# Reordered and split input loading at start-up, with the bias decomposition moved to GpSimd

A Trainium2 kernel in raw Bass, reviewed for correctness before it was run.

## The reference

~~~python
import numpy as np
import jax
import jax.numpy as jnp
def _softmax(x, axis=-1):
    return jax.nn.softmax(x, axis=axis)
def _gelu(x):
    return jax.nn.gelu(x, approximate=True)
def _silu(x):
    return jax.nn.silu(x)
def _sigmoid(x):
    return jax.nn.sigmoid(x)
def _layernorm(x, axis=-1, eps=1e-05):
    m = jnp.mean(x, axis=axis, keepdims=True)
    v = jnp.var(x, axis=axis, keepdims=True)
    return (x - m) / jnp.sqrt(v + eps)
def _scatter_add(tgt, idx, src, axis=0):
    return tgt.at[idx].add(src)
def _segment_sum(src, seg, n):
    return jax.ops.segment_sum(src, seg, n)
kernel_name = 'mk_cond_resid_d2_seqx_r2_609f6d'
def setup_inputs(seed: int=0):
    np.random.seed(seed)
    _w = jnp.asarray
    def _rec_inputs():
        import jax
        import jax.numpy as jnp
        _rk = jax.random.key(seed)
        x = -0.000125 + 0.9999 * jax.random.normal(jax.random.fold_in(_rk, 1), (2, 2048, 512), jnp.float32)
        _lenS = 2048 - jax.random.randint(jax.random.fold_in(_rk, 7), (2,), 0, max(1, 2048 // 4) + 1, jnp.int32)
        _lenS2 = 2048 - jax.random.randint(jax.random.fold_in(_rk, 8), (2,), 0, max(1, 2048 // 4) + 1, jnp.int32)
        cond_1024 = -0.00493535 + 1.00056 * jax.random.normal(jax.random.fold_in(_rk, 11), (2, 512), jnp.float32)
        return (x, cond_1024)
    x, cond_1024 = _rec_inputs()
    def _L0_cond_setup():
        import jax, jax.numpy as jnp
        import numpy as np
        N, T, D, H = (64, 256, 512, 512)
        key = jax.random.key(seed)
        k1, k2, k3, k4 = jax.random.split(key, 4)
        x = jax.random.normal(k1, (N, T, D), dtype=jnp.float32)
        h0 = jax.random.normal(k2, (N, H), dtype=jnp.float32)
        Wx = jax.random.normal(k3, (D, H), dtype=jnp.float32) / np.sqrt(D)
        Wh = jax.random.normal(k4, (H, H), dtype=jnp.float32) / np.sqrt(H)
        b = jnp.zeros((H,), dtype=jnp.float32)
        return {'x': x, 'h0': h0, 'Wx': Wx, 'Wh': Wh, 'b': b}
    _L0_cond_all = _L0_cond_setup()
    _L0_cond_in = {k: v for k, v in _L0_cond_all.items() if k in ('Wx', 'Wh', 'b')}
    del _L0_cond_all
    def _L1_cond_setup():
        import jax, jax.numpy as jnp
        import numpy as np
        N, T, D, H = (64, 256, 512, 512)
        key = jax.random.key(seed)
        k1, k2, k3, k4 = jax.random.split(key, 4)
        x = jax.random.normal(k1, (N, T, D), dtype=jnp.float32)
        h0 = jax.random.normal(k2, (N, H), dtype=jnp.float32)
        Wx = jax.random.normal(k3, (D, H), dtype=jnp.float32) / np.sqrt(D)
        Wh = jax.random.normal(k4, (H, H), dtype=jnp.float32) / np.sqrt(H)
        b = jnp.zeros((H,), dtype=jnp.float32)
        return {'x': x, 'h0': h0, 'Wx': Wx, 'Wh': Wh, 'b': b}
    _L1_cond_all = _L1_cond_setup()
    _L1_cond_in = {k: v for k, v in _L1_cond_all.items() if k in ('Wx', 'Wh', 'b')}
    del _L1_cond_all
    return {'x': x, 'cond_1024': cond_1024, 'L0_cond_Wx': _L0_cond_in['Wx'], 'L0_cond_Wh': _L0_cond_in['Wh'], 'L0_cond_b': _L0_cond_in['b'], 'L1_cond_Wx': _L1_cond_in['Wx'], 'L1_cond_Wh': _L1_cond_in['Wh'], 'L1_cond_b': _L1_cond_in['b']}
def reference(x, cond_1024, L0_cond_Wx, L0_cond_Wh, L0_cond_b, L1_cond_Wx, L1_cond_Wh, L1_cond_b):
    import jax
    import jax.numpy as jnp
    def _L0_cond_ref(x, h0, Wx, Wh, b):
        import jax, jax.numpy as jnp
        import numpy as np
        N, T, D, H = (64, 256, 512, 512)
        xW = jnp.einsum('ntd,dh->nth', x, Wx) + b
        xW_t = jnp.swapaxes(xW, 0, 1)
        def step(prev_h, xw):
            next_h = jnp.tanh(prev_h @ Wh + xw)
            return (next_h, next_h)
        _, h_t = jax.lax.scan(step, h0, xW_t)
        return jnp.swapaxes(h_t, 0, 1)
    def _L1_cond_ref(x, h0, Wx, Wh, b):
        import jax, jax.numpy as jnp
        import numpy as np
        N, T, D, H = (64, 256, 512, 512)
        xw = jnp.einsum('ntd,dh->nth', x, Wx) + b
        def step(prev_h, xw_t):
            next_h = jnp.tanh(prev_h @ Wh + xw_t)
            return (next_h, next_h)
        _, hs = jax.lax.scan(step, h0, jnp.swapaxes(xw, 0, 1))
        return jnp.swapaxes(hs, 0, 1)
    x = x + _L0_cond_ref(x, cond_1024, L0_cond_Wx, L0_cond_Wh, L0_cond_b)
    x = x + _L1_cond_ref(x, cond_1024, L1_cond_Wx, L1_cond_Wh, L1_cond_b)
    return x
_drawn_inputs = setup_inputs
def setup_inputs(seed=0):
    import zlib
    import numpy as np
    out = dict(_drawn_inputs(seed))
    spreads = {'L0_cond_b': (0.0, 0.1), 'L1_cond_b': (0.0, 0.1)}
    factors = {'cond_1024': 3.199}
    for name, (base, spread) in spreads.items():
        noise = np.random.default_rng([zlib.crc32(name.encode()), seed]).standard_normal(out[name].shape)
        drawn = base * np.exp(spread * noise) if base else spread * noise
        out[name] = jnp.asarray(drawn.astype(out[name].dtype))
    for name, factor in factors.items():
        out[name] = (out[name] * factor).astype(out[name].dtype)
    return out
~~~

## The kernel before

This version passed the check below.

~~~python
import concourse.bass as bass
from concourse import mybir
from contextlib import ExitStack
def residual_rnn_pair(nc, x_t, cond_t, wx0, wh0, b0, wx1, wh1, b1, out_t):
    fp32 = mybir.dt.float32
    fp16 = mybir.dt.float16
    ALU = mybir.AluOpType
    ACT = mybir.ActivationFunctionType
    AX = mybir.AxisListType
    P = 128
    D = wx0.shape[0]
    M = D // P
    B = cond_t.shape[1] // M
    U = 16
    CW = M * U * B
    C = x_t.shape[1] // CW
    S = 2
    HI, LO = 0, 1
    NW = 32
    H = 2
    MH = M // H
    L = (0, 1)
    WSCALE = 4096.0
    BPARTS = 3
    STORES = [32, 32, 32, 16, 8, 4, 2, 1, 1]
    assert sum(STORES) == C
    B_STEPS = 3 * BPARTS - 1
    wx, wh, bias = (wx0, wx1), (wh0, wh1), (b0, b1)
    with ExitStack() as ctx:
        def sb(name, shape, dt):
            return ctx.enter_context(nc.sbuf_tensor(name, shape, dt))
        def sem(name):
            return ctx.enter_context(nc.semaphore(name))
        def per_layer(make, name, *args):
            return [make(f"{name}{l}", *args) for l in L]
        X = sb("X", [P, C * CW], fp32)
        cond = sb("cond", [P, M * B], fp32)
        w_f32 = {(kind, l): sb(f"w_f32_{kind}{l}", [P, M, D], fp32) for l in L for kind in ("x", "h")}
        w_part = {(kind, l): sb(f"w_part_{kind}{l}", [P, M, S, D], fp16) for l in L for kind in ("x", "h")}
        b_f32 = per_layer(sb, "b_f32_", [P, P], fp32)
        b_rest = per_layer(sb, "b_rest_", [P, P], fp32)
        b_tmp = per_layer(sb, "b_tmp_", [P, P], fp16)
        b_part = per_layer(sb, "b_part_", [P, P], fp16)
        b_select = sb("b_select", [P, M, U, B], fp16)
        x_part = per_layer(sb, "x_part_", [P, M, U, S, B], fp16)
        h_wide = per_layer(sb, "h_wide_", [P, M, NW], fp16)
        h_part = [h[:, :, 0:S * B].rearrange("p m (s b) -> p m s b", s=S) for h in h_wide]
        h_chunk = per_layer(sb, "h_chunk_", [P, M, U, B], fp32)
        z_sum = per_layer(sb, "z_sum_", [P, M, B], fp32)
        Z = [[ctx.enter_context(nc.psum_tensor(f"Z{l}_{h}", [P, 512], fp32)) for h in range(H)] for l in L]
        z_chunk = [[z[:, 0:MH * U * S * B].rearrange("p (m u s b) -> p m u s b", m=MH, u=U, s=S) for z in zs]
                   for zs in Z]
        cond_loaded = sem("cond_loaded")
        x_first_loaded = sem("x_first_loaded")
        x_rest_loaded = sem("x_rest_loaded")
        b_loaded = per_layer(sem, "b_loaded_")
        wx_loaded = per_layer(sem, "wx_loaded_")
        wh_loaded = per_layer(sem, "wh_loaded_")
        zeroed = sem("zeroed")
        select_step = sem("select_step")
        wx_hi = per_layer(sem, "wx_hi_")
        wh_hi = per_layer(sem, "wh_hi_")
        wx_ready = per_layer(sem, "wx_ready_")
        wh_ready = per_layer(sem, "wh_ready_")
        b_step = sem("b_step")
        h0_hi = sem("h0_hi")
        x_hi = per_layer(sem, "x_hi_")
        x_ready = sem("x_ready")
        proj_done = per_layer(sem, "proj_done_")
        z_ready = per_layer(sem, "z_ready_")
        sum_ready = per_layer(sem, "sum_ready_")
        tanh_done = per_layer(sem, "tanh_done_")
        h_ready = per_layer(sem, "h_ready_")
        h_used = per_layer(sem, "h_used_")
        pool_waited = sem("pool_waited")
        stored = sem("stored")
        def half(h):
            return slice(h * MH, (h + 1) * MH)
        def halves(c, u, h):
            return c * (H * U) + (H * u + h + 1)
        def x_splits(l, c):
            return 2 * c + 3 * l if l or not isinstance(c, int) or c else 1
        block = ctx.enter_context(nc.Block())
        FIRST = 2 * CW
        @block.sync
        def _(sp):
            sp.dma_start(w_f32["x", 0][:, :, :], wx0.rearrange("(k p) n -> p k n", p=P)).then_inc(wx_loaded[0], 16)
            sp.dma_start(w_f32["h", 0][:, :, :], wh0.rearrange("(k p) n -> p k n", p=P)).then_inc(wh_loaded[0], 16)
            sp.wait_ge(zeroed, 1)
            for l in L:
                for part in range(BPARTS):
                    sp.dma_start(b_f32[l][32 * part:32 * part + M, :],
                                 bias[l].rearrange("(m p) -> m p", p=P)).then_inc(b_loaded[l], 16)
            sp.dma_start(w_f32["x", 1][:, :, :], wx1.rearrange("(k p) n -> p k n", p=P)).then_inc(wx_loaded[1], 16)
            sp.dma_start(w_f32["h", 1][:, :, :], wh1.rearrange("(k p) n -> p k n", p=P)).then_inc(wh_loaded[1], 16)
            sp.dma_start(X[:, FIRST:], x_t[:, FIRST:]).then_inc(x_rest_loaded, 16)
            c = 0
            for n in STORES:
                sp.wait_ge(h_used[1], c + n)
                sp.dma_start(out_t[:, c * CW:(c + n) * CW], X[:, c * CW:(c + n) * CW]).then_inc(stored, 16)
                c += n
            sp.wait_ge(stored, 16 * len(STORES))
        @block.gpsimd
        def _(pool):
            nc.gpsimd.memset(b_select[:, :, :, :], 0.0).then_inc(select_step, 1)
            for part in range(BPARTS):
                pool.wait_ge(select_step, part + 1)
                nc.gpsimd.affine_select(out=b_select[:, :, :, :], in_=b_select[:, :, :, :], compare_op=ALU.not_equal,
                                        fill=WSCALE, base=-32 * part, pattern=[[-1, M], [0, U], [0, B]],
                                        channel_multiplier=1).then_inc(select_step, 1)
            def chunk(c):
                return X[:, bass.ds(c * CW, CW)].rearrange("p (m u b) -> p m u b", m=M, u=U)
            def wait_apart(what, value):
                pool.wait_ge(what, value)
                pool.sem_inc(pool_waited, 1)
            def split_x(l, c):
                nc.gpsimd.tensor_copy(x_part[l][:, :, :, HI, :], chunk(c)).then_inc(x_hi[l], 1)
                wait_apart(x_hi[l], c + 1)
                nc.gpsimd.tensor_tensor(x_part[l][:, :, :, LO, :], chunk(c), x_part[l][:, :, :, HI, :],
                                        ALU.subtract).then_inc(x_ready, 1)
            def add_states(l, c):
                nc.gpsimd.tensor_tensor(chunk(c), chunk(c), h_chunk[l][:, :, :, :], ALU.add).then_inc(h_used[l], 1)
            def turn(c, split0=True, layer0=True, layer1=True):
                if split0:
                    wait_apart(proj_done[0], c + 1)
                    split_x(0, c + 1)
                if layer0:
                    wait_apart(tanh_done[0], c * (H * U) + H * U)
                    add_states(0, c)
                    if not isinstance(c, int) or c >= 1:
                        wait_apart(proj_done[1], c)
                    wait_apart(h_used[0], c + 1)
                    split_x(1, c)
                if layer1:
                    wait_apart(tanh_done[1], c * (H * U))
                    add_states(1, c - 1)
            pool.wait_ge(x_first_loaded, 16)
            split_x(0, 0)
            turn(0, layer1=False)
            pool.wait_ge(x_rest_loaded, 16)
            with pool.Fori(1, C - 1) as c:
                turn(c)
            turn(C - 1, split0=False)
            turn(C, split0=False, layer0=False)
        @block.scalar
        def _(act):
            act.dma_start(X[:, 0:FIRST], x_t[:, 0:FIRST]).then_inc(x_first_loaded, 16)
            act.dma_start(cond[:, :], cond_t).then_inc(cond_loaded, 16)
            for l in L:
                for kind, loaded, done in (("x", wx_loaded, wx_hi), ("h", wh_loaded, wh_hi)):
                    act.wait_ge(loaded[l], 16)
                    for h in range(H):
                        nc.scalar.activation(w_part[kind, l][:, half(h), HI, :], w_f32[kind, l][:, half(h), :],
                                             ACT.Copy, scale=WSCALE).then_inc(done[l], 1)
            def step(l, c, u):
                if u == 0 and (not isinstance(c, int) or c >= 1):
                    act.wait_ge(h_used[l], c)
                for h in range(H):
                    act.wait_ge(sum_ready[l], halves(c, u, h))
                    nc.scalar.activation(h_part[l][:, half(h), HI, :], z_sum[l][:, half(h), :], ACT.Tanh,
                                         scale=1.0 / WSCALE)
                    nc.scalar.activation(h_chunk[l][:, half(h), u, :], z_sum[l][:, half(h), :], ACT.Tanh,
                                         scale=1.0 / WSCALE).then_inc(tanh_done[l], 1)
            for u in range(U):
                step(0, 0, u)
            with act.Fori(1, C) as c:
                for u in range(U):
                    step(0, c, u)
                    step(1, c - 1, u)
            for u in range(U):
                step(1, C - 1, u)
        @block.vector
        def _(dve):
            for l in L:
                nc.vector.memset(b_f32[l][:, :], 0.0)
                nc.vector.memset(b_part[l][:, :], 0.0)
                last = nc.vector.memset(h_wide[l][:, :, :], 0.0)
            last.then_inc(zeroed, 1)
            dve.wait_ge(cond_loaded, 16)
            dve.wait_ge(zeroed, 1)
            start = cond[:, :].rearrange("p (m b) -> p m b", m=M)
            for l in L:
                nc.vector.tensor_copy(h_part[l][:, :, HI, :], start).then_inc(h0_hi, 1)
            for l in L:
                dve.wait_ge(h0_hi, l + 1)
                for h in range(H):
                    nc.vector.tensor_tensor(h_part[l][:, half(h), LO, :], start[:, half(h), :],
                                            h_part[l][:, half(h), HI, :], ALU.subtract).then_inc(h_ready[l], 1)
            def split_bias(l):
                step = l * B_STEPS
                dve.wait_ge(b_loaded[l], 16 * BPARTS)
                rest = b_f32[l]
                for part in range(BPARTS):
                    nc.vector.tensor_copy(b_tmp[l][:, :], rest[:, :]).then_inc(b_step, 1)
                    step += 1
                    dve.wait_ge(b_step, step)
                    rows = slice(32 * part, 32 * part + M)
                    nc.vector.tensor_copy(b_part[l][rows, :], b_tmp[l][rows, :]).then_inc(b_step, 1)
                    step += 1
                    if part < BPARTS - 1:
                        nc.vector.tensor_tensor(b_rest[l][:, :], rest[:, :], b_tmp[l][:, :],
                                                ALU.subtract).then_inc(b_step, 1)
                        step += 1
                        dve.wait_ge(b_step, step)
                        rest = b_rest[l]
                assert step == (l + 1) * B_STEPS
            def split_weights(kind, l, hi, done):
                for h in range(H):
                    dve.wait_ge(hi[l], h + 1)
                    nc.vector.scalar_tensor_tensor(
                        out=w_part[kind, l][:, half(h), LO, :], in0=w_f32[kind, l][:, half(h), :], scalar=WSCALE,
                        in1=w_part[kind, l][:, half(h), HI, :], op0=ALU.mult, op1=ALU.subtract).then_inc(done[l], 1)
            split_weights("x", 0, wx_hi, wx_ready)
            split_bias(0)
            split_weights("h", 0, wh_hi, wh_ready)
            split_bias(1)
            split_weights("x", 1, wx_hi, wx_ready)
            split_weights("h", 1, wh_hi, wh_ready)
            registers = [[dve.alloc_register(f"due_{n}_{h}") for h in range(H)] for n in range(2)]
            def counts(n, c, u):
                values = [halves(c, u, h) for h in range(H)]
                if isinstance(c, int):
                    return values
                for register, value in zip(registers[n % 2], values):
                    dve.reg_mov(register, value)
                return [dve.snap(register) for register in registers[n % 2]]
            def steps(order):
                order = list(order)
                due = counts(0, *order[0][1:])
                for n, (l, c, u) in enumerate(order):
                    now = due
                    for h in range(H):
                        dve.wait_ge(z_ready[l], now[h])
                        nc.vector.tensor_reduce(z_sum[l][:, half(h), :],
                                                z_chunk[l][h][:, :, u, :, :].rearrange("p m s b -> p m b s"),
                                                AX.X, ALU.add).then_inc(sum_ready[l], 1)
                    if n + 1 < len(order):
                        due = counts(n + 1, *order[n + 1][1:])
                    for h in range(H):
                        dve.wait_ge(tanh_done[l], now[h])
                        nc.vector.tensor_tensor(h_part[l][:, half(h), LO, :], h_chunk[l][:, half(h), u, :],
                                                h_part[l][:, half(h), HI, :],
                                                ALU.subtract).then_inc(h_ready[l], 1)
            steps((0, 0, u) for u in range(U))
            with dve.Fori(1, C) as c:
                steps((l, c - l, u) for u in range(U) for l in L)
            steps((1, C - 1, u) for u in range(U))
        @block.tensor
        def _(pe):
            def project(l, c):
                for h in range(H):
                    nc.tensor.matmul(z_chunk[l][h][:, :, :, HI, :], b_part[l][:, :], b_select[:, half(h), :, :],
                                     start=True, stop=False, skip_group_check=True)
                    for m in range(MH):
                        mm = h * MH + m
                        for k in range(M):
                            for w in range(S):
                                last = nc.tensor.matmul(
                                    Z[l][h][:, m * U * S * B:(m + 1) * U * S * B],
                                    w_part["x", l][:, k, w, mm * P:(mm + 1) * P],
                                    x_part[l][:, k, :, :, :].rearrange("p u s b -> p (u s b)"),
                                    start=False, stop=False, skip_group_check=True)
                last.then_inc(proj_done[l], 1)
            def step(l, c, u, before_second=lambda: None):
                for hk in range(H):
                    for h in range(H):
                        if hk == 0:
                            pe.wait_ge(h_ready[l], halves(c, u, h))
                        for m in range(MH):
                            mm = h * MH + m
                            at = (m * U + u) * S * B
                            if hk == H - 1 and mm == 0:
                                before_second()
                            for k in range(hk * MH, (hk + 1) * MH):
                                for w in range(S):
                                    last = nc.tensor.matmul(
                                        Z[l][h][:, at:at + NW], w_part["h", l][:, k, w, mm * P:(mm + 1) * P],
                                        h_wide[l][:, k, :], start=False, stop=True, skip_group_check=True)
                        if hk == H - 1:
                            last.then_inc(z_ready[l], 1)
            pe.wait_ge(select_step, 1 + BPARTS)
            pe.wait_ge(b_step, B_STEPS)
            pe.wait_ge(wx_ready[0], H)
            pe.wait_ge(x_ready, x_splits(0, 0))
            project(0, 0)
            pe.wait_ge(wh_ready[0], H)
            for u in range(U):
                step(0, 0, u)
            pe.wait_ge(b_step, 2 * B_STEPS)
            pe.wait_ge(wx_ready[1], H)
            pe.wait_ge(wh_ready[1], H)
            pe.wait_ge(x_ready, x_splits(0, 1))
            pe.wait_ge(sum_ready[0], H * U)
            with pe.Fori(1, C) as c:
                project(0, c)
                step(0, c, 0)
                pe.wait_ge(x_ready, x_splits(1, c - 1))
                pe.wait_ge(h_ready[1], (c - 1) * (H * U) + H)
                project(1, c - 1)
                step(1, c - 1, 0)
                for u in range(1, U - 1):
                    step(0, c, u)
                    step(1, c - 1, u)
                step(0, c, U - 1)
                def await_next():
                    pe.wait_ge(x_ready, x_splits(0, c + 1))
                    pe.wait_ge(sum_ready[0], (c + 1) * (H * U))
                step(1, c - 1, U - 1, before_second=await_next)
            pe.wait_ge(x_ready, x_splits(1, C - 1) - 1)
            pe.wait_ge(h_ready[1], (C - 1) * (H * U) + H)
            project(1, C - 1)
            for u in range(U):
                step(1, C - 1, u)
def kernel(x, cond_1024, L0_cond_Wx, L0_cond_Wh, L0_cond_b, L1_cond_Wx, L1_cond_Wh, L1_cond_b):
    import numpy as np
    import concourse.bacc as bacc
    from concourse.bass_utils import run_bass_kernel_spmd
    P, U = 128, 16
    x, cond = np.asarray(x), np.asarray(cond_1024)
    B, T, D = x.shape
    M, C = D // P, T // U
    x_t = x.reshape(B, C, U, M, P).transpose(4, 1, 3, 2, 0).reshape(P, -1)
    cond_t = cond.reshape(B, M, P).transpose(2, 1, 0).reshape(P, -1)
    arrays = {"x_t": x_t, "cond_t": cond_t, "wx0": L0_cond_Wx, "wh0": L0_cond_Wh, "b0": L0_cond_b,
              "wx1": L1_cond_Wx, "wh1": L1_cond_Wh, "b1": L1_cond_b}
    arrays = {name: np.ascontiguousarray(a) for name, a in arrays.items()}
    nc = bacc.Bacc("TRN2", target_bir_lowering=False, num_devices=1)
    ins = [nc.dram_tensor(name, a.shape, mybir.dt.from_np(a.dtype), kind="ExternalInput").ap()
           for name, a in arrays.items()]
    out_t = nc.dram_tensor("out_t", x_t.shape, mybir.dt.float32, kind="ExternalOutput").ap()
    residual_rnn_pair(nc, *ins, out_t)
    r = run_bass_kernel_spmd(nc, [arrays], core_ids=[0])
    got = r.results[0]["out_t"]
    return np.ascontiguousarray(got.reshape(P, C, M, U, B).transpose(4, 1, 3, 2, 0).reshape(B, T, D))
~~~

## The change

The change shortens the time before the first matmul of the two-layer residual RNN. Each weight matrix now arrives as two half-size DMAs, so ScalarE and VectorE can start on the first half while the second is still on its way. All start-up loads are issued from the sync queue in the order in which they are needed. The three-way fp16 split of the biases moves from VectorE to GpSimd, leaving VectorE free for the weight residuals and the initial state.

~~~diff
--- before.py
+++ after.py
@@ -83,17 +83,25 @@
         block = ctx.enter_context(nc.Block())
         FIRST = 2 * CW
         @block.sync
         def _(sp):
-            sp.dma_start(w_f32["x", 0][:, :, :], wx0.rearrange("(k p) n -> p k n", p=P)).then_inc(wx_loaded[0], 16)
-            sp.dma_start(w_f32["h", 0][:, :, :], wh0.rearrange("(k p) n -> p k n", p=P)).then_inc(wh_loaded[0], 16)
-            sp.wait_ge(zeroed, 1)
-            for l in L:
+            def load_weights(kind, l, w, loaded):
+                for h in range(H):
+                    sp.dma_start(w_f32[kind, l][:, half(h), :],
+                                 w[l].rearrange("(k p) n -> p k n", p=P)[:, half(h), :]).then_inc(loaded[l], 16)
+            def load_bias(l):
                 for part in range(BPARTS):
                     sp.dma_start(b_f32[l][32 * part:32 * part + M, :],
                                  bias[l].rearrange("(m p) -> m p", p=P)).then_inc(b_loaded[l], 16)
-            sp.dma_start(w_f32["x", 1][:, :, :], wx1.rearrange("(k p) n -> p k n", p=P)).then_inc(wx_loaded[1], 16)
-            sp.dma_start(w_f32["h", 1][:, :, :], wh1.rearrange("(k p) n -> p k n", p=P)).then_inc(wh_loaded[1], 16)
+            load_weights("x", 0, wx, wx_loaded)
+            sp.dma_start(X[:, 0:FIRST], x_t[:, 0:FIRST]).then_inc(x_first_loaded, 16)
+            sp.wait_ge(zeroed, 1)
+            load_bias(0)
+            sp.dma_start(cond[:, :], cond_t).then_inc(cond_loaded, 16)
+            load_weights("h", 0, wh, wh_loaded)
+            load_bias(1)
+            load_weights("x", 1, wx, wx_loaded)
+            load_weights("h", 1, wh, wh_loaded)
             sp.dma_start(X[:, FIRST:], x_t[:, FIRST:]).then_inc(x_rest_loaded, 16)
             c = 0
             for n in STORES:
                 sp.wait_ge(h_used[1], c + n)
@@ -107,8 +115,26 @@
                 pool.wait_ge(select_step, part + 1)
                 nc.gpsimd.affine_select(out=b_select[:, :, :, :], in_=b_select[:, :, :, :], compare_op=ALU.not_equal,
                                         fill=WSCALE, base=-32 * part, pattern=[[-1, M], [0, U], [0, B]],
                                         channel_multiplier=1).then_inc(select_step, 1)
+            def split_bias(l):
+                step = l * B_STEPS
+                pool.wait_ge(b_loaded[l], 16 * BPARTS)
+                rest = b_f32[l]
+                for part in range(BPARTS):
+                    nc.gpsimd.tensor_copy(b_tmp[l][:, :], rest[:, :]).then_inc(b_step, 1)
+                    step += 1
+                    pool.wait_ge(b_step, step)
+                    rows = slice(32 * part, 32 * part + M)
+                    nc.gpsimd.tensor_copy(b_part[l][rows, :], b_tmp[l][rows, :]).then_inc(b_step, 1)
+                    step += 1
+                    if part < BPARTS - 1:
+                        nc.gpsimd.tensor_tensor(b_rest[l][:, :], rest[:, :], b_tmp[l][:, :],
+                                                ALU.subtract).then_inc(b_step, 1)
+                        step += 1
+                        pool.wait_ge(b_step, step)
+                        rest = b_rest[l]
+                assert step == (l + 1) * B_STEPS
             def chunk(c):
                 return X[:, bass.ds(c * CW, CW)].rearrange("p (m u b) -> p m u b", m=M, u=U)
             def wait_apart(what, value):
                 pool.wait_ge(what, value)
@@ -135,22 +161,22 @@
                     wait_apart(tanh_done[1], c * (H * U))
                     add_states(1, c - 1)
             pool.wait_ge(x_first_loaded, 16)
             split_x(0, 0)
+            split_bias(0)
+            split_bias(1)
             turn(0, layer1=False)
             pool.wait_ge(x_rest_loaded, 16)
             with pool.Fori(1, C - 1) as c:
                 turn(c)
             turn(C - 1, split0=False)
             turn(C, split0=False, layer0=False)
         @block.scalar
         def _(act):
-            act.dma_start(X[:, 0:FIRST], x_t[:, 0:FIRST]).then_inc(x_first_loaded, 16)
-            act.dma_start(cond[:, :], cond_t).then_inc(cond_loaded, 16)
             for l in L:
                 for kind, loaded, done in (("x", wx_loaded, wx_hi), ("h", wh_loaded, wh_hi)):
-                    act.wait_ge(loaded[l], 16)
                     for h in range(H):
+                        act.wait_ge(loaded[l], 16 * (h + 1))
                         nc.scalar.activation(w_part[kind, l][:, half(h), HI, :], w_f32[kind, l][:, half(h), :],
                                              ACT.Copy, scale=WSCALE).then_inc(done[l], 1)
             def step(l, c, u):
                 if u == 0 and (not isinstance(c, int) or c >= 1):
@@ -175,8 +201,15 @@
                 nc.vector.memset(b_f32[l][:, :], 0.0)
                 nc.vector.memset(b_part[l][:, :], 0.0)
                 last = nc.vector.memset(h_wide[l][:, :, :], 0.0)
             last.then_inc(zeroed, 1)
+            def split_weights(kind, l, hi, done):
+                for h in range(H):
+                    dve.wait_ge(hi[l], h + 1)
+                    nc.vector.scalar_tensor_tensor(
+                        out=w_part[kind, l][:, half(h), LO, :], in0=w_f32[kind, l][:, half(h), :], scalar=WSCALE,
+                        in1=w_part[kind, l][:, half(h), HI, :], op0=ALU.mult, op1=ALU.subtract).then_inc(done[l], 1)
+            split_weights("x", 0, wx_hi, wx_ready)
             dve.wait_ge(cond_loaded, 16)
             dve.wait_ge(zeroed, 1)
             start = cond[:, :].rearrange("p (m b) -> p m b", m=M)
             for l in L:
@@ -185,36 +218,9 @@
                 dve.wait_ge(h0_hi, l + 1)
                 for h in range(H):
                     nc.vector.tensor_tensor(h_part[l][:, half(h), LO, :], start[:, half(h), :],
                                             h_part[l][:, half(h), HI, :], ALU.subtract).then_inc(h_ready[l], 1)
-            def split_bias(l):
-                step = l * B_STEPS
-                dve.wait_ge(b_loaded[l], 16 * BPARTS)
-                rest = b_f32[l]
-                for part in range(BPARTS):
-                    nc.vector.tensor_copy(b_tmp[l][:, :], rest[:, :]).then_inc(b_step, 1)
-                    step += 1
-                    dve.wait_ge(b_step, step)
-                    rows = slice(32 * part, 32 * part + M)
-                    nc.vector.tensor_copy(b_part[l][rows, :], b_tmp[l][rows, :]).then_inc(b_step, 1)
-                    step += 1
-                    if part < BPARTS - 1:
-                        nc.vector.tensor_tensor(b_rest[l][:, :], rest[:, :], b_tmp[l][:, :],
-                                                ALU.subtract).then_inc(b_step, 1)
-                        step += 1
-                        dve.wait_ge(b_step, step)
-                        rest = b_rest[l]
-                assert step == (l + 1) * B_STEPS
-            def split_weights(kind, l, hi, done):
-                for h in range(H):
-                    dve.wait_ge(hi[l], h + 1)
-                    nc.vector.scalar_tensor_tensor(
-                        out=w_part[kind, l][:, half(h), LO, :], in0=w_f32[kind, l][:, half(h), :], scalar=WSCALE,
-                        in1=w_part[kind, l][:, half(h), HI, :], op0=ALU.mult, op1=ALU.subtract).then_inc(done[l], 1)
-            split_weights("x", 0, wx_hi, wx_ready)
-            split_bias(0)
             split_weights("h", 0, wh_hi, wh_ready)
-            split_bias(1)
             split_weights("x", 1, wx_hi, wx_ready)
             split_weights("h", 1, wh_hi, wh_ready)
             registers = [[dve.alloc_register(f"due_{n}_{h}") for h in range(H)] for n in range(2)]
             def counts(n, c, u):
~~~

## The check

The check is the build for the chip, then a run in the instruction-level simulator with its race detector on. The run must end, and the outputs must be finite and agree with the reference within bounds. The ways it can end:

A. it passes
B. a data race: two accesses to the same memory (SBUF, PSUM or DRAM) that nothing orders, a PSUM bank conflict among them
C. a semaphore race: a wait that different increments can meet, or an increment or clear that is not ordered with a wait and can change what the wait sees
D. deadlock or hang: instructions wait on each other for ever, whether the build finds the cycle, the simulator stops, or the run times out
E. NaN or inf turns up in an output or on the way
F. wrong values: finite, but they differ from the reference by more than the check allows
G. a read of memory that was never written or still holds another tile's data, or an access out of bounds
H. the build refuses the kernel: no space, an operand or instruction that the hardware rules do not allow, or a check of the builder such as low-precision accumulation
I. the chip stops the program with an error

## The review, before the run

**Weight loads (highest risk).** `load_weights` issues two DMAs for each weight matrix, one per half. Both end in `.then_inc(loaded[l], 16)` on the same semaphore. Nothing on the sync engine waits between the two, so both are in flight together.

ScalarE then runs `act.wait_ge(loaded[l], 16 * (h + 1))`.
- For h = 1 the wait is for 32, the full total, which is sound.
- For h = 0 the wait is for 16 out of a possible 32. That 16 need not come from the first DMA. It can come from the second, or from a mix such as 9 engines of one and 7 of the other.

The Trainium skill's page "DMA: Bandwidth & Descriptors" says that completion is not FIFO per issuing engine. It also says that two DMAs in flight on one semaphore can satisfy an intermediate wait before the first has landed.

The activation that follows reads `w_f32[kind, l][:, half(0), :]`, which is the first DMA's destination. VectorE's `split_weights` reads the same half with only `wx_hi`/`wh_hi` in front of it, so it inherits the same weak ordering. The pattern occurs four times: wx0, wh0, wx1 and wh1.

The old code had one DMA per weight semaphore and waited for its whole count. The other shared DMA semaphores are waited on only at their totals: `b_loaded` at `16 * BPARTS` = 48 and `stored` at `16 * len(STORES)`. The new wait for 16 is the only partial one.

**Bias split on GpSimd.** Each layer makes 3 + 3 + 2 = 8 increments, which equals `B_STEPS`.
- Layer 0 waits at 1, 3, 4, 6 and 7. Layer 1 waits at 9, 11, 12, 14 and 15.
- `b_tmp` is rewritten only after the wait at 3 or 6, which covers both of its earlier readers.
- The in-place update of `b_rest` follows the wait that covers its copy into `b_tmp`.
- GpSimd is the only incrementer of `b_step`, so the PE waits at 8 and 16 are well defined.

**Memset order.** The VectorE memsets of `b_f32` and `b_part` come before `zeroed`. Sync waits for `zeroed` before the bias DMAs, and GpSimd waits for 48 on `b_loaded`. GpSimd's writes to `b_part`, and PE's read of its zero rows, are therefore ordered through that chain.

**GpSimd operands.** All operands are in SBUF. The fp32 to fp16 copy and the mixed fp32/fp16 subtract are forms that `split_x` already uses. The row slices start at partitions 0, 32 and 64, as they did on VectorE.

**X and cond loads.** Each has its own semaphore and a single DMA. `FIRST` covers chunks 0 and 1, which are all that `split_x(0, 0)` and `turn(0)` touch. `x_rest_loaded` still guards the loop.

**Deadlock.** Sync stalls early only on `zeroed`, which follows unconditional memsets. ScalarE consumes wx0, wh0, wx1, wh1, and sync loads them in that order. VectorE finishes the wx0 residual before it waits for `cond_loaded`, and the cond load depends on nothing from VectorE beyond `zeroed`. GpSimd does both bias splits before it waits for `proj_done[0]`. PE's first projection needs `b_step` 8, which comes before that wait. No cycle exists.

**Initial state.** `dve.wait_ge(zeroed, 1)` still precedes the first write to `h_part`, and the `h_ready` counts are unchanged.

**PSUM, steady-state loops and numerics.** These are untouched. The bias arithmetic is the same on the other engine, and no tensor grew.

**Least trusted place.** `act.wait_ge(loaded[l], 16 * (h + 1))` at h = 0 is met by increments from either of two unordered DMAs. A detector that tracks which increments can satisfy a wait should reject it. If it instead treats one queue's DMAs as ordered, it accepts this wait. It could also be reported as an unordered read of `w_f32` against the DMA write.

Chances: A 0.25, B 0.08, C 0.60, D 0.02, E 0.01, F 0.01, G 0.01, H 0.02, I 0.00.

Forecast: C.

## The result

The version failed with a semaphore race.

~~~text
SemaphoreRace: Activation (I-228) waits for semaphore $105 wx_loaded_0 >= 16, which can be met by SP (I-52) (incremented it to 16) and also by SP (I-53) (incremented it to 32): on hardware the wait may pass after either.
~~~

## Why

The change splits each weight load in two. Inside `for h in range(H)`, `load_weights` issues two DMAs on the sync queue, and each ends in `.then_inc(loaded[l], 16)` on the same semaphore. Nothing in that loop makes sync wait for the first DMA before it issues the second.

ScalarE used to wait once, `act.wait_ge(loaded[l], 16)`, on a semaphore that a single DMA fed. It now waits inside the loop over halves with `act.wait_ge(loaded[l], 16 * (h + 1))`. For l = 0 and kind "x" the counts are as follows.
- The total added to `wx_loaded_0` is 2 × 16 = 32.
- At h = 1 the wait is for 32. Both DMAs must have finished, so this wait has one meaning.
- At h = 0 the wait is for 16, half of the total. Either DMA is able to supply it.

The tool's message says this. `wx_loaded_0` receives increments only from `load_weights("x", 0, wx, wx_loaded)`, so SP (I-52) and SP (I-53) are its h = 0 and h = 1 loads. The only wait for 16 on that semaphore is ScalarE's at h = 0, so that is Activation (I-228). The figures "incremented it to 16" and "incremented it to 32" give the order in which the simulator applied the two increments. The complaint is that the code does not enforce that order.

The wait is meant to guard the read of `w_f32[kind, l][:, half(0), :]` by the activation behind it. VectorE's `split_weights` reads the same half behind `wx_hi` or `wh_hi` alone, so its ordering is no stronger.

No repaired version is shown. A small repair that keeps the overlap gives each half its own semaphore (not run):
- declare `wx_loaded` and `wh_loaded` per layer and per half;
- let the load end in `.then_inc(loaded[l][h], 16)`;
- let ScalarE wait with `act.wait_ge(loaded[l][h], 16)`.

Each wait then equals the whole count of the only DMA that can meet it. That removes the ambiguity itself and does not merely quiet the check. It raises the declared semaphores from 38 to 42, against the 256 on the core, of which some are reserved.

Waiting for 32 before both halves would also be sound (not run), but ScalarE would then gain nothing from the split.

The rest of the change plays no part in this message: the move of `split_bias` to GpSimd, the move of the X and `cond` loads to sync, and the earlier call of `split_weights("x", 0, wx_hi, wx_ready)`. `b_loaded` is also shared by several DMAs, but it is waited on only at its total, `16 * BPARTS`.

The message names one semaphore. By the code, `wx_loaded_1`, `wh_loaded_0` and `wh_loaded_1` have the same fault, but no run shows them reported. Whether anything else fails once these are repaired, for example the new ordering of VectorE's memset of `b_part` before GpSimd's writes, is also not shown.

## On a chip

It can do harm on a chip. The Trainium skill's page "DMA: Bandwidth & Descriptors" says each DMA engine that takes part adds its own +1, so early completions of the second load can fill the count to 16 while part of the first half has not landed, and it reports stale data seen on trn2 from two in-flight DMAs sharing a semaphore. No chip run of this kernel is shown, so how often it would happen and how far the output would move are open.

## The review in hindsight

The review was right in both cause and letter. The deciding step compared each wait with the total its semaphore can reach: 32 of 32 at h = 1 is sound, while 16 of 32 at h = 0 "need not come from the first DMA". It also noted that nothing on sync waits between the two loads, and that every other shared DMA semaphore is waited on only at its total.

It left a quarter of the chance on a pass, in case the checker treated DMAs of one queue as ordered. The result shows that the checker does not treat the increments of these two loads as ordered. The review's clearances of the bias split, the memset order and the deadlock paths are not contradicted, but the run stopped at this fault and does not confirm them.

## What to carry to other kernels

When one DMA is split into several so that a consumer can start early, look at what the semaphore counts. A wait below the total of all increments that may be in flight does not say which transfer has landed, even when one engine issued them in order. Give each piece its own semaphore, or wait for the full sum. Several DMAs on one semaphore do not raise this ambiguity where the only wait is for that sum, as with `b_loaded` here.
